# A change to a kernel

A Trainium2 kernel in raw Bass. Each change is traced through the code before it is run; then its result is given, and at the end why.

## The inputs

The reference program's inputs, by name, type and shape:

~~~text
x: float32 [12500, 128]
src: int32 [212500]
dst: int32 [212500]
edge_type_16: int32 [212500]
L0_gnn_weight: float32 [8, 128, 128]
L0_gnn_w_comp: float32 [16, 8]
L0_gnn_h_bias: float32 [128]
L1_gnn_W_neigh: float32 [128, 128]
L1_gnn_W_self: float32 [128, 128]
L1_gnn_b_self: float32 [128]
~~~

## The kernel

This version passes the check below. Parts that the changes do not touch are left out, as marked.

~~~python
import concourse.bass as bass
from concourse import mybir
from contextlib import ExitStack
import math
F32 = mybir.dt.float32
I32 = mybir.dt.int32
ALU = mybir.AluOpType
ACT = mybir.ActivationFunctionType
AX = mybir.AxisListType.X
BF16 = mybir.dt.bfloat16
DVE_ONLY = [mybir.EngineType.DVE]
P = 128
WIN = 16
CPG = 8
UNROLL = 8
SLOTS = 8
AHEAD = 8
WIDE_SLOTS = 4
TPH = 4
QUAD = TPH * P
SHIFT = 3 * QUAD
PLAIN = 24
# ... lines 23 to 28 left out
def gnn_kernel(nc, x_in, src, dst, etype, weight, w_comp, h_bias, w_neigh, w_self, b_self, x1_rows, out):
# ... lines 30 to 37 left out
    etiles = -(-n_edges // (P * P))
    chunks = etiles * P
    groups = chunks // CPG
# ... lines 41 to 50 left out
    nodes_p = tiles_p * P
    full_rows = ntiles * P
# ... lines 53 to 56 left out
    HALF = UNROLL // 2
# ... lines 58 to 70 left out
    for q in range(units):
        g0 = (plain_units + q) * UNROLL
# ... lines 73 to 77 left out
    def piece(q, h):
        g0 = (plain_units + q) * UNROLL
        before = sum(late_of(g) for g in range(g0, g0 + h))
        after = before + late_of(g0 + h)
# ... lines 82 to 85 left out
    with ctx:
        def sb(name, shape, dt=F32):
            return ctx.enter_context(nc.sbuf_tensor(name, shape, dt))
        def pb(name, shape):
            return ctx.enter_context(nc.psum_tensor(name, shape, F32))
        def sem(name):
            return ctx.enter_context(nc.semaphore(name))
        acc = sb("acc", [P, 2, nodes_p])
        mem = acc[:, :, :].rearrange("p k n -> p (k n)")
# ... lines 95 to 101 left out
        src_t = sb("src_t", [P, chunks + SLOTS * CPG], I32)
        rel_t = sb("rel_t", [P, chunks])
        base = sb("base", [1, chunks], I32)
        span = sb("span", [1, 2], I32)
        ident = sb("ident", [P, P])
        onesm = sb("onesm", [P, P])
        lane_i = sb("lane_i", [P, P], I32)
# ... lines 109 to 111 left out
        zeros_b = sb("zeros_b", [P, TPH, widest], BF16)
# ... lines 113 to 115 left out
        count_i = sb("count_i", [P, etiles + groups], I32)
        count_v = sb("count_v", [P, etiles + groups], I32)
        thr = sb("thr", [P, etiles + groups])
        padding = sb("padding", [P, etiles])
        expected = sb("expected", [P, etiles])
        lates = sb("lates", [P, etiles])
        lates8 = sb("lates8", [P, etiles])
        verdict = sb("verdict", [P, 8])
# ... lines 124 to 129 stand in the diff
        rel_l = sb("rel_l", [P, late_cols - PLAIN * CPG + CPG])
        base_l = sb("base_l", [1, late_cols - PLAIN * CPG + CPG], I32)
        late_b = sb("late_b", [P, UNROLL * CPG], BF16)
# ... lines 133 to 135 left out
        dst_1 = sb("dst_1", [P, UNROLL * CPG], I32)
        parts_i = sb("parts_i", [P, TPH, UNROLL * CPG], I32)
        deg_cols = sb("deg_cols", [P, ntiles])
        pos_i = sb("pos_i", [P, UNROLL * CPG], I32)
        place_i = sb("place_i", [P, 2, UNROLL * CPG], I32)
# ... lines 141 to 146 left out
        part_i = sb("part_i", [P, 1], I32)
# ... lines 148 to 150 left out
        bias_col = sb("bias_col", [P, 1])
# ... lines 152 to 166 left out
        zero = sb("zero", [P, 1])
# ... lines 168 to 173 left out
        work0 = first_layer(chunks).rearrange("p (t e) -> p t e", t=etiles)
# ... lines 175 to 194 left out
        src_i = sums[:, 0:chunks].rearrange("p (t e) -> p t e", t=etiles).bitcast(I32)
        dst_i = halves[:, 0:chunks].rearrange("p (t e) -> p t e", t=etiles).bitcast(I32)
        lo_and_end = stats[:, 0, :, :].rearrange("p a b -> p (a b)")[:, 0:etiles + 1]
        lo = lo_and_end[:, 0:etiles]
        flat = steps[:, :].rearrange("p (t e) -> p t e", t=etiles)
# ... lines 200 to 207 left out
        checks = ybank[0].rearrange("p (k e) -> p k e", k=TPH)
        next_lo = ybank[1][:, 0:etiles]
        tps = [pb(f"tps{i}", [P, TPH, P]) for i in range(2)]
# ... lines 211 to 213 left out
        lbank = [z[:, 0] for z in zbanks]
# ... lines 215 to 263 left out
        s_relc = sem("s_relc")
        s_set = sem("s_set")
        s_pad = sem("s_pad")
        s_ids = sem("s_ids")
# ... lines 268 to 270 left out
        s_bias = sem("s_bias")
# ... lines 272 to 274 left out
        s_srcf = sem("s_srcf")
        s_relf = sem("s_relf")
        s_lo = sem("s_lo")
        s_tr = sem("s_tr")
        s_trc = sem("s_trc")
        s_rowp = sem("s_rowp")
# ... lines 281 to 291 stand in the diff
            @block.sync
            def _(sp):
                sp.dma_start(src_i[:, 0, :], src[0:P * P].rearrange("(p e) -> p e", e=P)).then_inc(s_first, 16)
                sp.wait_ge(s_pad, 2)
                for dram, tile, t0 in ((dst, dst_i, 0), (src, src_i, 1)):
                    sp.dma_start(tile[:, t0:etiles - 1, :],
                                 dram[t0 * P * P:(etiles - 1) * P * P].rearrange("(t p e) -> p t e", p=P, e=P)).then_inc(s_ids, 16)
                    sp.dma_start(tile[0:last_tile_chunks, etiles - 1, :],
                                 dram[(etiles - 1) * P * P:full_chunks * P].rearrange("(p e) -> p e", e=P)).then_inc(s_ids, 16)
                    sp.dma_start(tile[last_tile_chunks:last_tile_chunks + 1, etiles - 1, 0:rest_edges],
                                 dram[full_chunks * P:n_edges].rearrange("(p e) -> p e", p=1)).then_inc(s_ids, 16)
                    if tile is dst_i:
                        sp.dma_start(bias_col[:, :], h_bias.rearrange("(p o) -> p o", o=1)).then_inc(s_bias, 16)
                sp.dma_start(wb, weight.rearrange("b i o -> i b o")).then_inc(s_w, 16)
                sp.dma_start(wn[:, :], w_neigh).then_inc(s_w, 16)
                sp.dma_start(ws[:, :], w_self).then_inc(s_w, 16)
                sp.dma_start(bself[:, :], b_self.rearrange("(p o) -> p o", p=1).to_broadcast([P, d])).then_inc(s_w, 16)
# ... lines 309 to 314 stand in the diff
                nc.gpsimd.iota(part_i[:, :], pattern=[[0, 1]], base=0, channel_multiplier=1).then_inc(s_const, 1)
                nc.gpsimd.iota(count_i[:, 0:etiles], pattern=[[P, etiles]], base=0, channel_multiplier=1).then_inc(s_const, 1)
                nc.gpsimd.iota(count_i[:, etiles:etiles + groups], pattern=[[1, groups]], base=0,
                               channel_multiplier=0).then_inc(s_const, 1)
                nc.gpsimd.memset(ident[:, :], 0.0).then_inc(s_pl, 1)
                pool.wait_ge(s_pl, 1)
                nc.gpsimd.affine_select(out=ident[:, :], in_=ident[:, :], compare_op=ALU.not_equal, fill=1.0, base=0,
                                        pattern=[[-1, P]], channel_multiplier=1).then_inc(s_const, 1)
                nc.gpsimd.memset(wc_blk[:, :, :], 0.0).then_inc(s_blk0, 1)
                nc.gpsimd.memset(src_t[:, chunks:chunks + SLOTS * CPG], 0).then_inc(s_const, 1)
# ... lines 325 to 330 left out
            @block.scalar
            def _(act):
                act.wait_ge(s_first, 16)
# ... lines 334 to 359 stand in the diff
                nc.vector.memset(src_i[:, etiles - 1, :], 0).then_inc(s_pad, 1)
                nc.vector.memset(zero[:, :], 0.0).then_inc(s_pad, 1)
                nc.vector.memset(onesm[:, :], 1.0)
# ... lines 363 to 366 left out
                nc.vector.memset(lo_and_end[:, etiles:etiles + 1], float(n_nodes))
# ... lines 368 to 373 left out
                nc.vector.tensor_scalar(padding[:, :], count_i[:, 0:etiles], float(full_chunks), None,
                                        ALU.is_ge).then_inc(s_dl, 1)
# ... lines 376 to 379 left out
                nc.vector.tensor_scalar(part_f[:, 1:2], part_f[:, 0:1], float(P // 2), None, ALU.is_ge).then_inc(s_dl, 1)
# ... lines 381 to 383 left out
                nc.vector.tensor_scalar(tri64[:, :], lanes[:, :], part_f[:, 0:1], None, ALU.is_ge).then_inc(s_dl, 1)
                dve.wait_ge(s_dl, 7)
                nc.vector.tensor_scalar(count_v[:, :], count_i[:, :], 2.0, -2.0 - 2.0 * BEHIND, ALU.mult,
                                        ALU.add).then_inc(s_dl, 1)
                nc.vector.tensor_scalar(xt[:, 0, :], lanes[:, :], float(P // 2), part_f[:, 1:2], ALU.is_ge,
                                        ALU.is_equal).then_inc(s_dl, 1)
                nc.vector.tensor_scalar(due[:, :], count_i[:, 0:etiles], QUAD / 8.5, -QUAD / 8.5, ALU.mult, ALU.add).then_inc(s_dl, 1)
                dve.wait_ge(s_dl, 10)
                nc.vector.tensor_scalar(count_v[:, :], count_v[:, :], 0.0, 3856.0, ALU.max, ALU.mult).then_inc(s_dl, 1)
                nc.vector.tensor_tensor(tri64[:, :], tri64[:, :], xt[:, 0, :], ALU.mult).then_inc(s_dl, 1)
# ... lines 394 to 396 left out
                nc.vector.tensor_scalar(thr[:, :], count_v[:, :], float(FRONT), float(QUAD), ALU.min,
                                        ALU.mult).then_inc(s_dl, 1)
                dve.wait_ge(s_dl, 14)
                nc.vector.scalar_tensor_tensor(out=thr[:, :], in0=count_i[:, :], scalar=float(PLAIN), in1=thr[:, :],
                                               op0=ALU.is_ge, op1=ALU.mult).then_inc(s_dl, 1)
                dve.wait_ge(s_dl, 15)
                nc.vector.tensor_scalar(expected[:, :], thr[:, 0:etiles], -early_share * P, P * 16.0 / 17.0, ALU.mult,
                                        ALU.add).then_inc(s_dl, 1)
                dve.wait_ge(s_ids, 96)
                nc.vector.tensor_reduce(lo, dst_i, AX, ALU.min).then_inc(s_dl, 1)
                nc.vector.tensor_scalar(work1, dst_i, float(n_nodes), None, ALU.min).then_inc(s_dl, 1)
                dve.wait_ge(s_dl, 18)
                nc.vector.tensor_scalar(lo, lo, float(n_nodes), None, ALU.min).then_inc(s_lo, 1)
# ... lines 410 to 413 left out
                nc.vector.tensor_tensor(apart, work0, thr[:, 0:etiles].unsqueeze(2).to_broadcast([P, etiles, P]),
                                        ALU.is_ge).then_inc(s_dl, 1)
                nc.vector.scalar_tensor_tensor(out=xt[:, 0, :], in0=work1[:, etiles - 1, :], scalar=float(n_nodes),
                                               in1=work1[:, etiles - 1, :], op0=ALU.is_lt, op1=ALU.mult).then_inc(s_dl, 1)
                nc.vector.tensor_reduce(hi[:, 0:etiles - 1], work1[:, 0:etiles - 1, :], AX, ALU.max).then_inc(s_dl, 1)
                nc.vector.tensor_tensor(flat[:, :, 0:P - 1], work1[:, :, 1:P], work1[:, :, 0:P - 1],
                                        ALU.subtract).then_inc(s_order, 1)
                dve.wait_ge(s_next, 1)
                nc.vector.tensor_tensor(flat[:, :, P - 1], next_lo, work1[:, :, P - 1], ALU.subtract).then_inc(s_order, 1)
                dve.wait_ge(s_dl, 21)
                nc.vector.tensor_reduce(lates[:, :], apart, AX, ALU.add).then_inc(s_dl, 1)
                nc.vector.tensor_reduce(hi[:, etiles - 1:etiles], xt[:, 0, :], AX, ALU.max).then_inc(s_dl, 1)
                dve.wait_ge(s_order, 2)
                nc.vector.tensor_reduce(loop_n[:, :], flat, AX, ALU.add).then_inc(s_order, 1)
                dve.wait_ge(s_dl, 23)
                dve.wait_ge(s_order, 3)
                nc.vector.tensor_tensor(lates[:, :], lates[:, :], loop_n[:, :], ALU.subtract).then_inc(s_order, 1)
                dve.wait_ge(s_order, 4)
                nc.vector.scalar_tensor_tensor(out=lates8[:, :], in0=padding[:, :], scalar=float(P), in1=lates[:, :],
                                               op0=ALU.mult, op1=ALU.add).then_inc(s_dl, 1)
                dve.wait_ge(s_dl, 24)
                nc.vector.scalar_tensor_tensor(out=lates[:, :], in0=padding[:, :], scalar=20.0, in1=lates[:, :],
                                               op0=ALU.mult, op1=ALU.add).then_inc(s_dl, 1)
# ... lines 437 to 439 left out
                nc.vector.tensor_tensor(apart, work0, work1, ALU.not_equal).then_inc(s_dl, 1)
                nc.vector.tensor_tensor(expected[:, :], hi, due[:, :], ALU.subtract).then_inc(s_dl, 1)
                nc.vector.tensor_tensor(due[:, :], due[:, :], lo, ALU.subtract).then_inc(s_dl, 1)
                nc.vector.tensor_tensor(padding[:, :], hi, lo, ALU.subtract).then_inc(s_dl, 1)
# ... lines 444 to 448 left out
                nc.vector.tensor_tensor(apart, apart, flat, ALU.mult).then_inc(s_order, 1)
                nc.vector.tensor_reduce(orders[:, 3:4], steps[:, :], AX, ALU.min).then_inc(s_order, 1)
                dve.wait_ge(s_order, 6)
                nc.vector.tensor_reduce(orders[:, 4:5], apart.rearrange("p t e -> p (t e)"), AX, ALU.max).then_inc(s_order, 1)
                dve.wait_ge(s_dl, 32)
                nc.vector.tensor_scalar(orders[:, 0:1], orders[:, 0:1], -1.0, None, ALU.add).then_inc(s_order, 1)
                nc.vector.tensor_scalar(orders[:, 3:4], orders[:, 3:4], -1.0, None, ALU.mult).then_inc(s_order, 1)
                nc.vector.tensor_scalar(orders[:, 2:3], verdict[:, 3:4], -float(SHIFT - WIN - 2 * QUAD), None,
                                        ALU.add).then_inc(s_dl, 1)
                dve.wait_ge(s_dl, 33)
                dve.wait_ge(s_order, 9)
                nc.vector.tensor_reduce(late[:, 0:1], orders[:, :], AX, ALU.max).then_inc(s_dl, 1)
                dve.wait_ge(s_dl, 34)
                nc.vector.tensor_tensor(late[0:1, 0:1], late[0:1, 0:1], lo[0:1, 0:1], ALU.max).then_inc(s_order, 1)
                for k, (q, m) in enumerate(quads):
                    dve.wait_ge(s_trr, k + 1)
                    nc.vector.tensor_copy(rel_t[:, q * P:(q + m) * P].rearrange("p (t e) -> p t e", t=m),
                                          tps[1][:, 0:m, :]).then_inc(s_relc, 1)
                dve.wait_ge(s_chk, 1)
# ... lines 468 to 473 stand in the diff
                wide_by = xout.rearrange("p s t f -> p (s t f)")[0:etiles, 0:8 * P].rearrange("p (s h c) -> p s h c", s=8, h=2)
                short_of = xin.rearrange("p s t f -> p (s t f)")[0:etiles, 0:8 * P].rearrange("p (s h c) -> p s h c", s=8, h=2)
                nc.vector.memset(wide_by, -FAR).then_inc(s_dl, 1)
# ... lines 477 to 494 left out
                for s in range(1, 9):
                    n = UNROLL * CPG - s
                    last = nc.vector.scalar_tensor_tensor(out=wide_by[:, s - 1, :, 0:n], in0=wide_by[:, s - 1, :, 0:n],
                                                          scalar=float(2 - REACH - P), in1=short_of[:, s - 1, :, 0:n],
                                                          op0=ALU.add, op1=ALU.min)
# ... lines 500 to 503 left out
                nc.vector.tensor_scalar(verdict[0:etiles, 4:5], verdict[0:etiles, 4:5], -float(DRIFT), None,
                                        ALU.add).then_inc(s_dl, 1)
                nc.vector.tensor_scalar(verdict[0:etiles, 5:6], verdict[0:etiles, 5:6], -1.0, -float(DRIFT), ALU.mult,
                                        ALU.add).then_inc(s_dl, 1)
                nc.vector.tensor_scalar(verdict[0:etiles, 6:7], verdict[0:etiles, 6:7], float(P), None,
                                        ALU.add).then_inc(s_dl, 1)
                dve.wait_ge(s_dl, 45)
                nc.vector.tensor_scalar(verdict[0:etiles, 7:8], verdict[0:etiles, 7:8], float(P - 1), None,
                                        ALU.add).then_inc(s_dl, 1)
                dve.wait_ge(s_dl, 49)
                nc.vector.tensor_reduce(late[0:etiles, 1:2], verdict[0:etiles, 3:8], AX, ALU.max).then_inc(s_dl, 1)
                dve.wait_ge(s_dl, 50)
# ... lines 516 to 527 stand in the diff
                nc.vector.tensor_scalar(flags[0:1, 2:3], flags[0:1, 0:1], float(WIN), None, ALU.is_lt).then_inc(s_dl, 1)
                dve.wait_ge(s_dl, 53)
                nc.vector.scalar_tensor_tensor(out=span[0:1, 1:2], in0=flags[0:1, 1:2], scalar=0.0,
                                               in1=flags[0:1, 2:3], op0=ALU.is_le, op1=ALU.mult).then_inc(s_dl, 1)
                dve.wait_ge(s_dl, 54)
                dve.wait_ge(s_w, 16 * (4 + CPG))
                dve.wait_ge(s_bias, 16)
            @block.tensor
            def _(pe):
                pe.wait_ge(s_const, 5)
                pe.wait_ge(s_firstf, 1)
                nc.tensor.transpose(tps[0][:, 0, :], work3, ident[:, :]).then_inc(s_firstt, 1)
                pe.wait_ge(w1.idx_ready, SLOTS)
                pe.wait_ge(s_relf, 1)
                pe.wait_ge(s_srcf, 1)
                for k, (q, m) in enumerate(quads):
                    if k:
                        pe.wait_ge(s_relc, k)
                    for j in range(m):
                        last = nc.tensor.transpose(tps[1][:, j, :], work2[:, q + j, :], ident[:, :])
                    last.then_inc(s_trr, 1)
                    if k == 0:
                        for j in range(m):
                            last = nc.tensor.transpose(tps[0][:, j, :], work0[:, q + j, :], ident[:, :])
                        last.then_inc(s_tr, 1)
                    if k == 0:
                        nc.tensor.matmul(next_lo, next_chunk, lo, start=True, stop=False)
                        nc.tensor.matmul(next_lo, next_tile, lo_and_end[:, 1:etiles + 1], start=False,
                                         stop=True).then_inc(s_next, 1)
                pe.wait_ge(s_tot, 1)
                nc.tensor.matmul(checks[0:etiles, 0, :], lates[:, :], tri64[:, :], start=True, stop=True)
# ... lines 559 to 572 stand in the diff
                for k, (q, m) in enumerate(quads):
                    if k:
                        pe.wait_ge(s_trc, k)
# ... lines 576 to 589 stand in the diff
        in_order = nc.values_load(span[0:1, 1:2], min_val=0, max_val=1,
                                  skip_runtime_bounds_check_because="a comparison's result")
        def gather_groups(pool, w, table, first=0):
            def body(i, us):
                for u in us:
                    s = u % SLOTS
                    pool.wait_ge(w.idx_ready, i * UNROLL + u + 1)
                    pool.sem_inc(w.turn, 1)
# ... lines 598 to 609 left out
        def forget_gathers(pool, w):
            for s in range(SLOTS):
                pool.wait_ge(w.gathered[s], groups // SLOTS * 16 * CPG)
            pool.dma_reset(range(w.gathered[0].num, w.gathered[-1].num + 1))
        def stage_first_indices(w):
            for s in range(SLOTS):
                nc.scalar.copy(idx[:, s, :], src_t[:, s * CPG:(s + 1) * CPG]).then_inc(w.idx_ready, 1)
        def stage_indices(w, i, u):
            nc.scalar.copy(idx[:, u % SLOTS, :],
                           src_t[:, bass.ds((i * UNROLL + u + SLOTS) * CPG, CPG)]).then_inc(w.idx_ready, 1)
# ... lines 620 to 625 left out
        def add_group(dve, w, i, u, ready, kinds):
# ... lines 627 to 631 left out
            for c in range(CPG):
# ... lines 633 to 635 left out
                add = nc.vector.tensor_tensor(target, target, yps[u % 2][:, 0:kinds, c, :], ALU.add)
                add.then_inc(w.rmw if c < CPG - 1 else w.group_added, 1)
        def next_sweep(dve, w):
            nc.vector.tensor_scalar(lane[:, :], lane[:, :], float(WIN), None, ALU.add).then_inc(w.moved, 1)
# ... lines 640 to 642 left out
        def load_relations_by_body(sp, w):
            def relations(i, h, count):
                for q in range(count):
                    g0 = (i * UNROLL + h * HALF + q) * group_edges
# ... lines 647 to 650 left out
            def last_half():
                e0 = full_chunks * P
                part = last_group_chunks * n_rels
# ... lines 654 to 658 left out
                g0 = last_group * group_edges
# ... lines 660 to 809 left out
        def normalise(act, n, k, s=0, m=TPH):
            act.wait_ge(n.factors, k + 1)
            act.sem_inc(n.step_a, 1)
# ... lines 813 to 826 left out
        with nc.If(in_order):
            rows_read = sem("rows_read")
            marked = sem("marked")
            late_seen = sem("late_seen")
# ... lines 831 to 850 left out
            late_parts = [y.rearrange("p (v k) -> p v k", v=TPH) for y in ybank]
# ... lines 852 to 855 left out
            lanes_p = tps[0][:, 0, :]
            parts_p = tps[0][:, 1:3, :].rearrange("p a b -> p (a b)").rearrange("p (v k) -> p v k", v=TPH)
            bself_p = tps[0][:, 3, :]
            table_step = 9 * P
            table_parts = 16 * (4 * -(-full_rows // table_step) + 2)
            all_quads = last_quad + 1
            staged_at = {done_at(k) + 1: k for k in range(all_quads)}
# ... lines 863 to 877 stand in the diff
                    engine.wait_ge(semaphore, count)
            def tiles_of(k):
                return last_tiles if k == last_quad else TPH
            def stores(k):
                return (k // 2) * 48 + (80 if k == last_quad else 48)
            def narrow(g):
                return g < PLAIN
# ... lines 885 to 912 left out
            with nc.Block() as block:
                @block.sync
                def _(sp):
                    def relations(m, q):
                        g = m * HALF + q
                        i, h = divmod(m, 2)
                        if g < last_group:
                            sp.dma_start(erep[:, h, q, :],
                                         etype[g * group_edges:(g + 1) * group_edges].rearrange("(c e) -> c e", c=CPG)
                                         .unsqueeze(1).to_broadcast([CPG, n_rels, P])).then_inc(w1.relations_in[h], 16)
                            return
                        e0 = full_chunks * P
                        part = last_group_chunks * n_rels
# ... lines 926 to 1054 left out
                def _(act):
# ... lines 1056 to 1064 left out
                    def stage_quad(k):
                        act.wait_ge(w1.group_added, done_at(k))
                        after(act, n1.product, k)
                        nc.scalar.copy(stage[:, 0:tiles_of(k)], mem[:, SHIFT + k * QUAD:SHIFT + k * QUAD + tiles_of(k) * P]
                                       ).then_inc(n1.staged, 1)
                    def clear_quad(k):
                        n0 = k * QUAD
                        act.wait_ge(n1.product, k + 1)
                        nc.scalar.copy(mem[:, SHIFT + n0:SHIFT + n0 + QUAD],
                                       zero[:, 0:1].to_broadcast([P, QUAD])).then_inc(n1.zeroed, 1)
                        act.wait_ge(stored1[k % 2], stores(k))
                        nc.scalar.copy(mem[:, 2 * SHIFT + n0:2 * SHIFT + n0 + QUAD],
                                       bias_col[:, 0:1].to_broadcast([P, QUAD])).then_inc(n1.zeroed, 1)
                    for g in range(groups + 6):
                        if g < groups:
# ... lines 1080 to 1085 stand in the diff
                            roots_of(n1, out_at[g])
                            normalise_quad(n1, out_at[g])
                        if g in cleared_at:
                            clear_quad(cleared_at[g])
                    for k in range(all_quads):
                        m = tiles_of(k)
                        act.wait_ge(n2.turned, k + 1)
                        after(act, n2.product, k)
                        nc.scalar.copy(xt[:, 0:m, :], tps[1][:, 0:m, :]).then_inc(n2.xt_ready, 1)
# ... lines 1095 to 1097 left out
                def _(dve):
                    def add_windows(n, k, base_n, sums):
# ... lines 1100 to 1102 left out
                        nc.vector.tensor_tensor(xout[:, k % 2, 0:m], xin[:, k % 2, 0:m], sums[:, 0:m, :],
                                                ALU.add).then_inc(n.added, 1)
# ... lines 1105 to 1115 left out
                    def quad_factors(n, k):
# ... lines 1117 to 1120 left out
                        nc.vector.scalar_tensor_tensor(out=shift[:, :], in0=mv[:, :, 0], scalar=-1.0, in1=rstd[:, :],
                                                       op0=ALU.mult, op1=ALU.mult).then_inc(n.factors, 1)
# ... lines 1123 to 1136 left out
                    def quad_means(k):
# ... lines 1138 to 1141 left out
                        nc.vector.tensor_tensor(xin[:, k % 2, 0:m], xin[:, k % 2, 0:m],
                                                bself_p.unsqueeze(1).to_broadcast([P, m, d]), ALU.add).then_inc(n2.rdeg, 1)
# ... lines 1144 to 1146 left out
                        nc.vector.tensor_tensor(own, own, tps[1][:, 0:m, :].rearrange("p t e -> p (t e)"),
                                                ALU.add).then_inc(n2.deg, 1)
                        dve.wait_ge(n2.deg, k + 1)
                        nc.vector.tensor_tensor(stage[:, 0:m].rearrange("p t e -> p (t e)"),
                                                mem[:, k * QUAD:k * QUAD + m * P], rdeg[:, k % 2, 0:m * P],
                                                ALU.mult).then_inc(n2.staged, 1)
# ... lines 1153 to 1158 left out
                    def scale(g):
                        m = g // HALF
                        after(dve, rows_read, g - 3)
                        nc.vector.tensor_tensor(
                            oh1[:, g % 4], rel_t[:, g * CPG:(g + 1) * CPG].unsqueeze(2).to_broadcast([P, CPG, WIN]),
                            lane[:, :].unsqueeze(1).to_broadcast([P, CPG, WIN]), ALU.is_equal).then_inc(w1.onehot, 1)
                        after(dve, w1.z_done, g - 3)
                        dve.wait_ge(w1.wc_ready, m + 1)
                        dve.wait_ge(w1.onehot, g + 1)
                        nc.vector.tensor_tensor(
                            a[:, g % 4], oh1[:, g % 4].unsqueeze(2).to_broadcast([P, CPG, n_bases, WIN]),
                            wcp[:, m % 2, g % HALF, :].rearrange("p (c b) -> p c b", c=CPG).unsqueeze(3)
                            .to_broadcast([P, CPG, n_bases, WIN]), ALU.mult).then_inc(w1.a_ready, 1)
                    def add_sums(g):
                        first = 1 if narrow(g) else 0
                        _, starts = nc.values_load_multi_w_load_instructions(
                            base[0:1, g * CPG:(g + 1) * CPG], engines=DVE_ONLY, min_val=0, max_val=n_nodes,
                            skip_runtime_bounds_check_because="clamped to the number of nodes, and acc is padded")
                        dve.wait_ge(w1.y_done, g + 1)
                        after(dve, w1.group_added, g)
                        for c in range(CPG):
                            target = kinds3[:, first:3, bass.ds(starts[c], WIN)]
                            if c:
# ... lines 1182 to 1209 stand in the diff
                        if g + 2 < groups:
# ... lines 1211 to 1216 stand in the diff
                    nc.vector.tensor_copy(lanes_p, lanes[:, :]).then_inc(ruled, 1)
                    nc.vector.scalar_tensor_tensor(out=rel_t[:, 0:PLAIN * CPG], in0=loops_b[:, 0:PLAIN * CPG],
                                                   scalar=float(4 * WIN), in1=rel_t[:, 0:PLAIN * CPG], op0=ALU.mult,
                                                   op1=ALU.add).then_inc(ruled, 1)
# ... lines 1221 to 1226 left out
                    def late_onehot(j):
                        if j < PLAIN:
# ... lines 1229 to 1231 left out
                        else:
                            c0 = (j - PLAIN) * CPG
# ... lines 1234 to 1243 left out
                    def add_late(j):
# ... lines 1245 to 1253 left out
                        for c in range(real):
# ... lines 1255 to 1257 left out
                            add = nc.vector.tensor_tensor(target, target, late_sums[j % 4][:, c, 0:wide_by], ALU.add)
                            add.then_inc(w2.rmw if c < real - 1 else w2.group_added, 1)
                    done = 0
                    def mark_late(q):
                        c0 = (plain_units + q) * unit_cols
                        nc.vector.scalar_tensor_tensor(out=late_b[:, :], in0=src_t[:, c0:c0 + unit_cols],
                                                       scalar=float(full_rows), in1=loops_b[:, c0:c0 + unit_cols],
                                                       op0=ALU.is_ge, op1=ALU.subtract).then_inc(step, 1)
                        nc.vector.tensor_copy(base_f[0:1, :], base[0:1, c0:c0 + unit_cols]).then_inc(bases_kept, 1)
                        dve.wait_ge(step, 8 * q + 1)
                        nc.vector.tensor_scalar(away[:, :], late_b[:, :], -float(P * P), float(P * P), ALU.mult,
                                                ALU.add).then_inc(step, 1)
                    def keep_totals(q):
                        c0 = (plain_units + q) * unit_cols
# ... lines 1272 to 1383 left out
                def _(pe):
                    def rows_arrived(n, g):
                        pe.wait_ge(n.gathered[g % SLOTS], (g // SLOTS + 1) * 16 * CPG)
                    def bank_free(kind, which):
# ... lines 1388 to 1393 stand in the diff
                        bank_free("quad", k)
                        pe.wait_ge(n1.staged, k + 1)
# ... lines 1396 to 1401 stand in the diff
                        for q in range(HALF):
                            last = nc.tensor.matmul(wcp[:, m % 2, q, :], eoh[:, m % 2, q, :],
                                                    wc_blk[:, :, :].rearrange("p c b -> p (c b)"), start=True, stop=True)
                        last.then_inc(w1.wc_ready, 1)
                    def sum_group(g):
                        after(pe, w1.z_copied, g - 1)
# ... lines 1408 to 1412 left out
                    def early_sums(g):
                        bank_free("group", g)
# ... lines 1415 to 1427 left out
                    for g in range(groups + 4):
                        if g % HALF == 2 and g // HALF + 1 < 2 * bodies:
                            scale_by_relation(g // HALF + 1)
                        if g < groups:
                            sum_group(g)
                        if 1 <= g <= groups:
                            project_group(g - 1)
                        if g < groups:
# ... lines 1436 to 1441 stand in the diff
                        nc.tensor.matmul(own_base[q % 2], onesm[0:1, :], base_f[0:1, :], start=True, stop=True).then_inc(totalled, 1)
                    def rank_late(q):
                        pe.wait_ge(totals_kept, q + 1)
# ... lines 1445 to 1447 left out
                    def pack_group(q, h):
# ... lines 1449 to 1454 left out
                        values = carried[:, t % UNROLL, 0:CPG * TPH * many].rearrange("p (c v k) -> p c v k", c=CPG, v=TPH)
# ... lines 1456 to 1720 left out
~~~

## The check

Each version is built for the chip and then run in the instruction-level simulator with its race detector on. The run must end, and the outputs must be finite and agree with the reference within bounds. A version can fail by a data race, a semaphore race, a deadlock, NaN or inf, wrong values, a read of memory that it has not written, or a refusal by the build. The simulator fills memory that was never written with NaN and refuses most reads of bytes that still belong to an earlier tile. The race detector takes semaphore waits and drains, with what follows from them, as order. Queue order serves between TensorE's matmuls and transposes, except in the row-tile case below; on another engine it does not order a compute instruction's write after an earlier compute instruction's read, whatever the distance. It also counts as data races, when nothing orders them, two engines on one PSUM bank and 32-partition quadrant, reads included; two matmuls from different row tiles of one tiling mode into one bank and quadrant; and two Pool instructions in which different Q7 cores both read or both write the same 16 partitions, the cores being counted from each operand's start partition. A wait on an engine's compute instruction covers its earlier compute instructions. Most reads of SBUF or PSUM bytes last written under another tensor's name are refused, padding included.

## Change 1, to the kernel above

~~~diff
--- before.py
+++ after.py
@@ -124,6 +124,7 @@
         steps = sb("steps", [P, etiles * P])
         part_f = sb("part_f", [P, 2])
         loops_b = sb("loops_b", [P, chunks], BF16)
+        base_rows = sb("base_rows", [etiles, P], I32)
         loop_n = sb("loop_n", [P, etiles])
         orders = sb("orders", [P, 5])
         idx_l = sb("idx_l", [P, late_cols - PLAIN * CPG + CPG], I32)
@@ -281,11 +282,14 @@
         s_tot = sem("s_tot")
         s_chk = sem("s_chk")
         s_next = sem("s_next")
+        s_base = sem("s_base")
+        s_based = sem("s_based")
         s_order = sem("s_order")
         s_loops = sem("s_loops")
         s_loopc = sem("s_loopc")
         table_in = sem("table_in")
         table = nc.dram_tensor("x_x1_rows", (2 * full_rows, 2 * d), F32, kind="Internal").ap()
+        base_dram = nc.dram_tensor("chunk_bases", (etiles, P), I32, kind="Internal").ap()
         deg_rows = nc.dram_tensor("deg_rows", (1, nodes_p), F32, kind="Internal").ap()
         quads = [(q, min(TPH, etiles - q)) for q in range(0, etiles, TPH)]
         with nc.Block() as block:
@@ -309,6 +313,12 @@
                 sp.wait_ge(s_blk0, 1)
                 for c in range(CPG):
                     sp.dma_start(wc_blk[c * n_rels:(c + 1) * n_rels, c, :], w_comp).then_inc(s_w, 16)
+                sp.wait_ge(s_base, 1)
+                sp.dma_start(base_dram, base_rows[:, :]).then_inc(s_based, 16)
+                sp.wait_ge(s_based, 16)
+                sp.dma_start(base[0:1, 0:chunks], base_dram.rearrange("t e -> (t e)").rearrange("(o k) -> o k", o=1)
+                             ).then_inc(s_based, 16)
+                sp.wait_ge(s_based, 32)
             @block.gpsimd
             def _(pool):
                 nc.gpsimd.iota(lane_i[:, :], pattern=[[1, P]], base=0, channel_multiplier=0).then_inc(s_const, 1)
@@ -334,26 +344,23 @@
                 nc.scalar.copy(work3, src_i[:, 0, :]).then_inc(s_firstf, 1)
                 act.wait_ge(s_firstt, 1)
                 nc.scalar.copy(idx[:, :, :].rearrange("p s c -> p (s c)"), tps[0][:, 0, 0:SLOTS * CPG]).then_inc(w1.idx_ready, SLOTS)
-                act.wait_ge(s_ids, 96)
-                nc.scalar.copy(work0, src_i).then_inc(s_srcf, 1)
-                act.wait_ge(s_bias, 16)
-                parts = [(0, SHIFT, zero), (SHIFT, 2 * SHIFT, bias_col), (2 * SHIFT, nodes_p // 2, zero),
-                         (nodes_p // 2, nodes_p, zero)]
-                assert len(parts) == len(quads)
+                parts = [(0, SHIFT, zero), (2 * SHIFT, nodes_p // 2, zero), (nodes_p // 2, nodes_p, zero),
+                         (SHIFT, 2 * SHIFT, bias_col)]
                 act.wait_ge(s_pad, 3)
+                for k, (b0, b1, fill) in enumerate(parts):
+                    if k == len(parts) - 1:
+                        act.wait_ge(s_ids, 96)
+                        nc.scalar.copy(work0, src_i).then_inc(s_srcf, 1)
+                        act.wait_ge(s_bias, 16)
+                    nc.scalar.copy(acc[:, 0, b0:b1], fill[:, 0:1].to_broadcast([P, b1 - b0])).then_inc(s_set, 1)
                 for k, (q, m) in enumerate(quads):
                     act.wait_ge(s_tr, k + 1)
                     nc.scalar.copy(src_t[:, q * P:(q + m) * P], tps[0][:, 0:m, :]).then_inc(s_trc, 1)
-                    b0, b1, fill = parts[k]
-                    nc.scalar.copy(acc[:, 0, b0:b1], fill[:, 0:1].to_broadcast([P, b1 - b0])).then_inc(s_set, 1)
-                for k, (q, m) in enumerate(quads):
-                    act.wait_ge(s_loops, k + 1)
-                    nc.scalar.copy(loops_b[:, q * P:(q + m) * P], tps[1][:, 0:m, :]).then_inc(s_loopc, 1)
                 act.wait_ge(s_dl, 1)
                 nc.scalar.activation(std[:, 0:1], onesm[:, 0:1], ACT.Sqrt).then_inc(s_al, 1)
                 act.wait_ge(s_al, 1)
-                act.wait_ge(s_set, len(quads))
-                act.wait_ge(s_loopc, len(quads))
+                act.wait_ge(s_set, len(parts))
+                act.wait_ge(s_trc, len(quads))
             @block.vector
             def _(dve):
                 nc.vector.memset(dst_i[:, etiles - 1, :], int(FAR)).then_inc(s_pad, 1)
@@ -468,6 +475,7 @@
                 seen = scratch[0:etiles, 2 * P:6 * P].rearrange("p (k e) -> p k e", k=TPH)
                 units_in = seen.rearrange("p k (h c) -> p k h c", h=2)
                 nc.vector.tensor_copy(seen, checks[0:etiles, :, :]).then_inc(s_dl, 1)
+                nc.vector.tensor_copy(base_rows[:, :], checks[0:etiles, 2, :]).then_inc(s_base, 1)
                 dve.wait_ge(s_dl, 35)
                 span8 = scratch[0:etiles, 0:P - 16].rearrange("p (h c) -> p h c", h=2)
                 gap1 = scratch[0:etiles, 6 * P:7 * P - 1]
@@ -516,12 +524,7 @@
                 dve.wait_ge(s_order, 10)
                 nc.vector.tensor_tensor(late[0:etiles, 0:1], late[0:etiles, 0:1], late[0:etiles, 1:2],
                                         ALU.max).then_inc(s_lo, 1)
-                for k, (q, m) in enumerate(quads):
-                    dve.wait_ge(s_rowp, k + 1)
-                    nc.vector.tensor_copy(base[0:1, q * P:(q + m) * P].rearrange("p (t e) -> p t e", t=m),
-                                          lbank[k % 2][0:1, 0:m, :]).then_inc(s_relc, 1)
-                dve.wait_ge(s_relc, 2 * len(quads))
-                dve.wait_ge(s_rowp, len(quads) + 1)
+                dve.wait_ge(s_rowp, 1)
                 nc.vector.tensor_reduce(flags[0:1, 0:2], lbank[0][0:1, 0:2, :], AX, ALU.max).then_inc(s_dl, 1)
                 dve.wait_ge(s_dl, 51)
                 nc.vector.tensor_copy(span[0:1, 0:1], flags[0:1, 0:1]).then_inc(s_dl, 1)
@@ -559,14 +562,6 @@
                 nc.tensor.matmul(checks[0:etiles, 1, :], lates8[:, :], tri64[:, :], start=True, stop=True)
                 nc.tensor.matmul(checks[0:etiles, 2, :], lo, ident[:, :], start=True, stop=True)
                 nc.tensor.matmul(checks[0:etiles, 3, :], hi, ident[:, :], start=True, stop=True).then_inc(s_chk, 1)
-                for k, (q, m) in enumerate(quads):
-                    if k >= 2:
-                        pe.wait_ge(s_relc, len(quads) + k - 1)
-                    for j in range(m):
-                        last = nc.tensor.matmul(lbank[k % 2][0:1, j, :], lo[:, q + j:q + j + 1], ident[:, :],
-                                                start=True, stop=True)
-                    last.then_inc(s_rowp, 1)
-                pe.wait_ge(s_relc, 2 * len(quads) - 1)
                 pe.wait_ge(s_lo, 3)
                 nc.tensor.matmul(lbank[0][0:1, 0, :], wide, ident[:, :], start=True, stop=True)
                 nc.tensor.matmul(lbank[0][0:1, 1, :], late[:, 0:1], ident[:, :], start=True, stop=True).then_inc(s_rowp, 1)
@@ -576,14 +571,6 @@
                         for j in range(m):
                             last = nc.tensor.transpose(tps[0][:, j, :], work0[:, q + j, :], ident[:, :])
                         last.then_inc(s_tr, 1)
-                pe.wait_ge(s_order, 2)
-                pe.wait_ge(s_relc, len(quads))
-                for k, (q, m) in enumerate(quads):
-                    if k:
-                        pe.wait_ge(s_loopc, k)
-                    for j in range(m):
-                        last = nc.tensor.transpose(tps[1][:, j, :], flat[:, q + j, :], ident[:, :])
-                    last.then_inc(s_loops, 1)
         nc.all_engine_barrier()
         span_v = nc.values_load(span[0:1, 0:1], min_val=0, max_val=n_nodes - 1,
                                 skip_runtime_bounds_check_because="a difference of two node numbers")
@@ -863,15 +850,18 @@
             turned_at = {done_at(k) + 2: k for k in range(all_quads)}
             out_at = {done_at(k) + 3: k for k in range(all_quads)}
             cleared_at = {done_at(k) + 5: k for k in range(all_quads)}
+            loops_at = {4 + k: k for k in range(len(quads))}
             banks = [ybank[0], ybank[1], tps[1][:, :, :].rearrange("p t e -> p (t e)")]
             users = []
             bank_of, held_by = {}, {}
             for g in range(groups + 6):
-                for use in ([("group", g)] if g < groups else []) + ([("quad", turned_at[g])] if g in turned_at else []):
+                for use in (([("group", g)] if g < groups else []) + ([("quad", turned_at[g])] if g in turned_at else [])
+                            + ([("loops", loops_at[g])] if g in loops_at else [])):
                     bank_of[use] = len(users) % len(banks)
                     held_by[use] = users[len(users) - len(banks)] if len(users) >= len(banks) else None
                     users.append(use)
             windows = {g: banks[bank_of["group", g]].rearrange("p (k c n) -> p k c n", k=4, c=CPG) for g in range(groups)}
+            loops_in = {k: banks[bank_of["loops", k]].rearrange("p (t e) -> p t e", t=TPH) for k in range(len(quads))}
             turned = {k: banks[bank_of["quad", k]].rearrange("p (t e) -> p t e", t=TPH) for k in range(all_quads)}
             def after(engine, semaphore, count):
                 if count > 0:
@@ -1080,6 +1070,10 @@
                             act.wait_ge(w1.z_done, g + 1)
                             after(act, w1.y_done, g - 1)
                             nc.scalar.copy(zsb[:, g % 2], zps[g % 2][:, :, :, :]).then_inc(w1.z_copied, 1)
+                        if g in loops_at:
+                            q, m = quads[loops_at[g]]
+                            act.wait_ge(s_loops, loops_at[g] + 1)
+                            nc.scalar.copy(loops_b[:, q * P:(q + m) * P], loops_in[loops_at[g]][:, 0:m, :]).then_inc(s_loopc, 1)
                         if g in staged_at:
                             stage_quad(staged_at[g])
                         if g in out_at:
@@ -1182,28 +1176,30 @@
                                 dve.wait_ge(w1.rmw, g * (CPG - 1) + c)
                             add = nc.vector.tensor_tensor(target, target, windows[g][:, first:3, c, :], ALU.add)
                             add.then_inc(w1.rmw if c < CPG - 1 else w1.group_added, 1)
-                    half_cols = (groups - PLAIN) * CPG // 2
-                    for part in range(2):
-                        c0 = PLAIN * CPG + part * half_cols
-                        g0 = etiles + c0 // CPG
+                    def mark_early():
+                        half_cols = (groups - PLAIN) * CPG // 2
                         away_rows = steps[:, 0:half_cols]
-                        after(dve, marked, 2 * part)
-                        nc.vector.tensor_tensor(
-                            away_rows.rearrange("p (g c) -> p g c", c=CPG),
-                            src_t[:, c0:c0 + half_cols].rearrange("p (g c) -> p g c", c=CPG),
-                            thr[:, g0:g0 + half_cols // CPG].unsqueeze(2).to_broadcast([P, half_cols // CPG, CPG]),
-                            ALU.is_ge).then_inc(marked, 1)
-                        dve.wait_ge(marked, 2 * part + 1)
-                        nc.vector.scalar_tensor_tensor(out=src_t[:, c0:c0 + half_cols], in0=away_rows,
-                                                       scalar=float(full_rows), in1=src_t[:, c0:c0 + half_cols],
-                                                       op0=ALU.mult, op1=ALU.add).then_inc(marked, 1)
-                    dve.wait_ge(marked, 4)
-                    dve.sem_inc(late_seen, 1)
-                    nc.vector.memset(mem[:, nodes_p:nodes_p + 2 * SHIFT], 0.0).then_inc(marked, 1)
-                    dve.wait_ge(marked, 5)
+                        dve.wait_ge(s_loopc, len(quads))
+                        for part in range(2):
+                            c0 = PLAIN * CPG + part * half_cols
+                            g0 = etiles + c0 // CPG
+                            after(dve, marked, 1 + 2 * part)
+                            nc.vector.tensor_tensor(
+                                away_rows.rearrange("p (g c) -> p g c", c=CPG),
+                                src_t[:, c0:c0 + half_cols].rearrange("p (g c) -> p g c", c=CPG),
+                                thr[:, g0:g0 + half_cols // CPG].unsqueeze(2).to_broadcast([P, half_cols // CPG, CPG]),
+                                ALU.is_ge).then_inc(marked, 1)
+                            dve.wait_ge(marked, 2 + 2 * part)
+                            nc.vector.scalar_tensor_tensor(out=src_t[:, c0:c0 + half_cols], in0=away_rows,
+                                                           scalar=float(full_rows), in1=src_t[:, c0:c0 + half_cols],
+                                                           op0=ALU.mult, op1=ALU.add).then_inc(marked, 1)
+                        dve.wait_ge(marked, 5)
+                        dve.sem_inc(late_seen, 1)
                     relations_onehot(0)
                     scale(0)
                     scale(1)
+                    nc.vector.memset(mem[:, nodes_p:nodes_p + 2 * SHIFT], 0.0).then_inc(marked, 1)
+                    dve.wait_ge(marked, 1)
                     for g in range(groups + 4):
                         if g % HALF == 1 and g // HALF + 1 < 2 * bodies:
                             relations_onehot(g // HALF + 1)
@@ -1211,6 +1207,8 @@
                             scale(g + 2)
                         if 2 <= g < groups + 2:
                             add_sums(g - 2)
+                        if g == PLAIN - UNROLL - 4:
+                            mark_early()
                         if g in out_at:
                             quad_done(out_at[g])
                     dve.wait_ge(n1.zeroed, 2 * all_quads)
@@ -1388,6 +1386,8 @@
                         holder = held_by[kind, which]
                         if holder and holder[0] == "group":
                             pe.wait_ge(w1.group_added, holder[1] + 1)
+                        elif holder and holder[0] == "loops":
+                            pe.wait_ge(s_loopc, holder[1] + 1)
                         elif holder:
                             pe.wait_ge(n1.added, holder[1] + 1)
                     def turn_quad(k):
@@ -1396,6 +1396,12 @@
                         for j in range(tiles_of(k)):
                             last = nc.tensor.transpose(turned[k][:, j, :], stage[:, j, :], ident[:, :])
                         last.then_inc(n1.product, 1)
+                    def turn_loops(k):
+                        bank_free("loops", k)
+                        q, m = quads[k]
+                        for j in range(m):
+                            last = nc.tensor.transpose(loops_in[k][:, j, :], flat[:, q + j, :], ident[:, :])
+                        last.then_inc(s_loops, 1)
                     def scale_by_relation(m):
                         after(pe, w1.a_ready, m * HALF)
                         pe.wait_ge(w1.eoh_ready, m + 1)
@@ -1436,6 +1442,8 @@
                             early_sums(g)
                         if g in turned_at:
                             turn_quad(turned_at[g])
+                        if g in loops_at:
+                            turn_loops(loops_at[g])
                     def total_late(q):
                         pe.wait_ge(bases_kept, q + 1)
                         nc.tensor.matmul(unit_totals[q % 2], late_b[:, :], ones_b[:, :], start=True, stop=True)
~~~

### Trace

1. The diff, in order:
- New `base_rows` [etiles, P] I32 (512 bytes per partition).
- New semaphores `s_base`, `s_based`; new DRAM `chunk_bases`.
- SP stores `base_rows`, then loads `base[0:1, 0:chunks]`.
- ACT setup: fills of `acc[:, 0]` reordered and moved ahead of the `src_t` copies; `loops_b` copies removed.
- DVE setup: copy from `checks` row 2 into `base_rows`; per-quad `base` copies removed; `s_rowp` wait becomes 1.
- PE setup: row matmuls into `lbank` and transposes of `flat` removed.
- Main block: `loops_at` added to the rotation over three banks, with `loops_in`.
- ACT main: copies into `loops_b`.
- DVE main: marking moved into `mark_early`, memset of `mem` moved after `scale(1)`.
- PE main: `bank_free` learns "loops"; `turn_loops` runs after `early_sums` and `turn_quad`.

2. Base values. `matmul(checks[0:etiles, 2, :], lo, ident)` puts lo[e, t] at row t, column e. The flattened DRAM puts it at t*P+e, the place that the removed copies used. The DVE copy follows `s_chk` and converts fp32 in PSUM to int32 in SBUF. SP waits `s_base` 1 and stores (`s_based` 16), waits 16, loads (32), waits 32. The Trainium skill page "DMA: Bandwidth & Descriptors" asks for exactly such a completion wait before a dependent DMA, and the two DMAs are never in flight together. Closed.

3. Setup PE and DVE. The removed row matmuls carried waits on `s_relc` up to 2*len(quads)-1. The remaining use of `lbank[0]` is two matmuls ending in one `s_rowp` increment, and DVE waits 1. The DVE copies to `rel_t` precede the instruction behind `s_dl` 54, whose wait covers them. `flat` needed `s_order` 2 before; its readers are now behind the all-engine barrier, and DVE waited `s_order` 2 itself before its reduce. Closed.

4. ACT setup. The fills use `zero`, covered by `s_pad` 3 (three memsets increment it), and `bias_col`, covered by `s_bias` 16 before the last fill. Four fills give `s_set` 4 = len(parts). SP issues ids and bias without depending on ACT's fills, so no cycle appears. Whether any scratch view lies inside `acc[:, 0]` is in left-out lines, so nothing is charged there.

5. `mark_early`. The memset makes `marked` 1. Part 0 waits 1, increments to 2, waits 2, increments to 3. Part 1 waits 3, reaches 4, waits 4, reaches 5, then waits 5. `steps` is overwritten only after `s_loopc` 4, and each ACT copy behind it followed a PE transpose of `flat`, so PE's reads are covered. It runs at g = 24-8-4 = 12; if gathers ran `AHEAD` = 8 trips ahead, group 24 would be staged at 24-8 = 16. The waiter on `late_seen` is left out.

6. Bank rotation by hand. The removed assert gives len(quads) = 4, so `loops_at` = {4:0, 5:1, 6:2, 7:3}. With no node quad turned this early, users are G0 G1 G2 G3 G4 L0 G5 L1 G6 L2 G7 L3 G8, indices 0 to 12. Holders three back: L0 from G2, G5 from G3, L1 from G4, G6 from L0, L2 from G5, G7 from L1, L3 from G6, G8 from L2, G10 from L3. An earlier node quad would only make a holder at these places more recent. The mapping separates live banks; can each wait be met?

7. Trip 4 on PE. `turn_loops(0)` waits `group_added` 3 (G2). DVE adds G2 in its trip 4, after `scale(6)`, m = 1, `wc_ready` 2. PE's `scale_by_relation(1)` ran at trip 2 (2 % 4 == 2, 2 // 4 + 1 = 1). `scale(6)` also wants `z_done` 3, already produced. Met.

8. Trip 5 on PE. Order: `sum_group(5)`, `project_group(4)`, `early_sums(5)`, `turn_loops(1)`. `early_sums(5)` waits `group_added` 4 (G3). DVE adds G3 in trip 5 after `scale(7)`, m = 1, `wc_ready` 2: met. `turn_loops(1)` then has holder ("group", 4), so `pe.wait_ge(w1.group_added, holder[1] + 1)` waits for 5.

9. Who supplies the fifth `group_added`? `add_sums(g - 2)` for group 4 is in DVE trip 6. That trip first issues `if g + 2 < groups: scale(g + 2)`, namely `scale(8)`. There m = 8 // HALF = 2, and `dve.wait_ge(w1.wc_ready, m + 1)` waits for 3.

10. Who supplies the third `wc_ready`? `scale_by_relation` increments once per call through `last.then_inc(w1.wc_ready, 1)`. Call m = 1 is at PE trip 2; call m = 2 requires `g % HALF == 2` and `g // HALF + 1` = 2, hence PE trip 6. The m = 0 call must precede the loop, in a left-out line. PE trip 6 is after `turn_loops(1)` of trip 5 in PE's instruction stream.

11. Can anything break this? DVE cannot issue the addition before its blocked `scale(8)`, because raw program order puts that wait first. PE cannot reach trip 6 past its blocked wait. ACT's copying of `z_copied` or loops quad 0 adds neither semaphore. The cycle is PE on `group_added` 5, DVE on `wc_ready` 3, independent of timing.

12. Did the earlier rotation make such a wait? An isolated node quad at trip T has holder G(T-2); G(T+1) then has holder G(T-1). DVE trip T+1 may need `scale(T+3)`, whose relation product is issued at the start of PE trip T+1, before `early_sums`. That closes. Consecutive loops uses are what make trip 5 demand group 4 one trip too soon.

13. Remaining places. `loops_b` is read by DVE after the loop, behind `s_loopc` 4 taken in `mark_early`. ACT's copy at g waits `s_loops` k+1, and PE's reuse waits `s_loopc` k+1. These orders are sound but the second loops quad is never turned. Other left-out readers of `loops_b` cannot be checked.

14. Forecast: no certain value or race fault precedes the main loop. In it PE stops in trip 5 and DVE in trip 6, each needing the other's later instruction, on every schedule. The expected failure is a deadlock.

Verdict before the run: it deadlocks (chance of passing: 4 in 100).

### Result

The version deadlocked.

~~~text
DeadlockException: Deadlock detected!
simulate(): machine quiescent with 14 timeline(s) still parked — deadlock:
  Core 0: PE waits for DVE, DVE waits for PE.
  The program has branches, so an instruction said to be still to come may never run.
  Core 0: PE is stuck at I-37272 (Matmult, kernel.py:1403): group_added_o1 (Sem121) is 4 and must be >= 5. DVE I-10852 (TensorTensor, kernel.py:1177) would add 1, but comes 19 instructions after I-10775, where DVE is stuck; 203 more instructions would add to it.
  Core 0: DVE is stuck at I-10775 (EventSemaphore, just before kernel.py:1162): wc_ready_o1 (Sem114) is 2 and must be >= 3. PE I-37281 (Matmult, kernel.py:1409) would add 1, but comes 8 instructions after I-37272, where PE is stuck; 49 more instructions would add to it.
  Core 0: PL is stuck at I-1311 (RegisterMove, just before kernel.py:1022): rows_read (Sem220) is 6 and must be >= 7. PE I-37303 (Matmult, kernel.py:1421) would add 1, but comes 26 instructions after I-37272, where PE is stuck; 201 more instructions would 
~~~

## Trying a fix

Steps 8 to 10 found this fault: PE's `turn_loops(1)` in trip 5 wants `group_added` 5 while it is 4, and DVE's `scale(8)` wants `wc_ready` 3 while it is 2. The rotation must never demand group 4q before PE trip 4q+2, so the loops quads need other trips; here they are spaced.

~~~diff
--- before.py
+++ after.py
@@ -851,5 +851,5 @@
             out_at = {done_at(k) + 3: k for k in range(all_quads)}
             cleared_at = {done_at(k) + 5: k for k in range(all_quads)}
-            loops_at = {4 + k: k for k in range(len(quads))}
+            loops_at = {1 + 2 * k: k for k in range(len(quads))}
             banks = [ybank[0], ybank[1], tps[1][:, :, :].rearrange("p t e -> p (t e)")]
             users = []
~~~

Loops quads now fall in trips 1, 3, 5 and 7. L0 has no holder, each later one follows the previous loops quad, and G2 to G9 each follow the group two back, whose addition stands behind a `scale` whose relation product PE issues first. G10 follows L3. Node quads turned from trip 8 on still fit. The remaining risk is a second fault hidden by the deadlock, such as the reordered fills, moved marking or the left-out waiter on `late_seen`. Chance of passing: 74 in 100.

The patched version passed the check.

The run confirms that the deadlock is gone and that no second fault appears in the simulator; the patched version was not run on a chip. The patch cures the fault. It gives up loops quads in consecutive trips, but the last stays in trip 7, before `mark_early` in trip 12. The forecast's list of holders, which takes no node quad to be turned before trip 10, and its claim about node quads rest on the left-out `done_at`. No printed place needs the same mend.

## Why change 1 failed

The rule comes from the code: a bank's next user may wait only for a release that needs nothing the waiting engine issues later. Before the change, a lone node quad left the following group waiting for the group two back, whose addition stood behind a `scale` whose relation product PE had already issued. A chip would hang too: these are real semaphore waits, and the Trainium skill page "Debugging Trainium Hangs" names unsatisfiable semaphore waits as a cause. Not run on a chip.

The trace in hindsight. The trace's forecast was right. Steps 6 and 8 to 11 decided it, and the message bears out both counts and both stuck engines. The `wc_ready` value of 2 settles step 10's assumption that the call with m = 0 stands in a left-out line before the loop. Step 5's "group 24 would be staged at 24-8 = 16" rested on left-out gather code. The doubts of steps 4 and 13, about views inside `acc` and unseen readers of `loops_b`, are not settled by the deadlock. The patched version keeps those lines, so its pass settles them for the checker only.

To carry over. When a new user joins a bank rotation in a software-pipelined loop, list the users in order, find the one that each displaces, and check that its release needs nothing that the waiting engine issues later. Look most closely where new users stand in consecutive trips and around the trip that starts the next batch of work.
